# A change to a kernel

A Trainium2 kernel in raw Bass. Each change is traced through the code before it is run; then its result is given, and at the end why.

## The inputs

From the reference program:

~~~python
kernel_name = 'mk_decoder_preln_d1_seqx_r2_3ebc81'
~~~

The reference program's inputs, by name, type and shape:

~~~text
x: float32 [4, 2048, 512]
ctx_1024: float32 [4, 77, 512]
L0_attn_log_dt: float32 [64]
L0_attn_log_Lambda_real: float32 [64]
L0_attn_Lambda_imag: float32 [64]
L0_attn_V: complex64 [64, 64]
L0_attn_Vinv: complex64 [64, 64]
L0_xattn_Wq: float32 [512, 512]
L0_xattn_Wk: float32 [512, 512]
L0_xattn_Wv: float32 [512, 512]
L0_xattn_Wo: float32 [512, 512]
L0_ffn_W_exp: float32 [512, 2048]
L0_ffn_b_exp: float32 [2048]
L0_ffn_up_weights: float32 [11, 1024, 2, 2]
L0_ffn_up_bias: float32 [2048]
L0_ffn_down_weights: float32 [11, 1024, 2, 2]
L0_ffn_W_con: float32 [2048, 512]
L0_ffn_b_con: float32 [512]
L0_ffn_down_bias: float32 [512]
~~~

## The kernel

This version passes the check below. Parts that the changes do not touch are left out, as marked.

~~~python
import concourse.bass as bass
from concourse import mybir
from contextlib import ExitStack
import math
def decoder_layer(nc, x, ctxT, log_dt, log_re, lam_im, vt, vinv, wqT, wkT, wvT, woT, wexpT, bexp, upbias,
                  lo_up, lo_dn, hi_up, hi_dn, wcon, bcon, dbias, ident_in, out):
    F32, F32R, I32 = mybir.dt.float32, mybir.dt.float32r, mybir.dt.int32
    ALU = mybir.AluOpType
    ACT = mybir.ActivationFunctionType
    AX = mybir.AxisListType
    P = 128
    NB, S, D = x.shape
# ... lines 13 to 16 left out
    HD = D // NH
    KC = D // P
    HPC = P // HD
    CK = HPC * L
# ... lines 21 to 25 left out
    VW = [2 * HD, HPC * HD, HPC * HD]
    V_AT = [0, VW[0], VW[0] + VW[1], sum(VW)]
# ... lines 28 to 36 left out
    T = GT // P
    NG = NB * S // GT
# ... lines 39 to 82 left out
    ident = keep.put("ident", [P, P], F32)
# ... lines 84 to 198 left out
    X = r3.put("X", [P, 2 * T, D], F32)
# ... lines 200 to 210 left out
    xth, xtl = [t for _, t in sorted(xth, key=lambda v: v[0])], [t for _, t in sorted(xtl, key=lambda v: v[0])]
    U = nc.alloc_sbuf_tensor_at("U", [P, 4, GT], F32, offset=after_keep + 4 * T * D)
    before = spots[-1] + 8 * GT
# ... lines 214 to 229 left out
    G = [[nc.alloc_sbuf_tensor_at(f"G{q}_{c}", [P, GT], F32, offset=places[4 * c + q]) for c in range(HC)] for q in range(4)]
# ... lines 231 to 234 left out
    with ExitStack() as ctx:
        def sem(name):
            return ctx.enter_context(nc.semaphore(name))
        ps = ctx.enter_context(nc.psum_tensor("ps", [P, 8, 512], F32))
# ... lines 239 to 256 left out
        x_loaded, x1_stored = [sem(f"x_loaded{i}") for i in range(XS)], sem("x1_stored")
        ln_step, ln_var, ln_pow, ln_ready = sem("ln_step"), sem("ln_var"), sem("ln_pow"), sem("ln_ready")
        half_ready, xn1_ready = sem("half_ready"), sem("xn1_ready")
        t1_done, hi1_done, lo1_done = sem("t1_done"), sem("hi1_done"), sem("lo1_done")
        s5_done, x1_ready = sem("s5_done"), sem("x1_ready")
        x1_loaded, x2_stored = sem("x1_loaded"), sem("x2_stored")
        wq_loaded, wq_hi, wq_lo = sem("wq_loaded"), sem("wq_hi"), sem("wq_lo")
        wo_loaded, wo_hi, wo_lo = sem("wo_loaded"), sem("wo_hi"), sem("wo_lo")
        k_zero, v_zero, k_loaded, v_loaded = sem("k_zero"), sem("v_zero"), sem("k_loaded"), sem("v_loaded")
        p_zero = sem("p_zero")
        xn2_ready = sem("xn2_ready")
        pre_pe, pre_hi, pre_lo = sem("pre_pe"), sem("pre_hi"), sem("pre_lo")
        pe_slot, act_hi, dve_slot = sem("pe_slot"), sem("act_hi"), sem("dve_slot")
        s_done, top_ready, max_step, e_ready = sem("s_done"), sem("top_ready"), sem("max_step"), sem("e_ready")
        exp_ps, exp_done = sem("exp_ps"), sem("exp_done")
        sum_step, rinv_ready, p_ready = sem("sum_step"), sem("rinv_ready"), sem("p_ready")
        wc_loaded, wc_step, wc_ready = sem("wc_loaded"), sem("wc_step"), sem("wc_ready")
        wc_hi, wc_lo, wc_stored = sem("wc_hi"), sem("wc_lo"), sem("wc_stored")
        ob_loaded, ob_ready, out_stored = sem("ob_loaded"), sem("ob_ready"), sem("out_stored")
        x2_loaded = [sem(f"x2_loaded{i}") for i in range(2)]
        w_loaded = [sem(f"w_loaded{i}") for i in range(RING)]
        xn3_ready, x3_pe, x3_raw, x3_mix = sem("xn3_ready"), sem("x3_pe"), sem("x3_raw"), sem("x3_mix")
        x3_hi, x3_lo = sem("x3_hi"), sem("x3_lo")
        unit_done, first_copied, up_sum, gelu_done = sem("unit_done"), sem("first_copied"), sem("up_sum"), sem("gelu_done")
        mix_done, t1_mixed, t4_half, t4_mixed = sem("mix_done"), sem("t1_mixed"), sem("t4_half"), sem("t4_mixed")
        g_hi, g_lo = sem("g_hi"), sem("g_lo")
        xr_loaded, xr_ready, dn_sum, x_added, x_last = sem("xr_loaded"), sem("xr_ready"), sem("dn_sum"), sem("x_added"), sem("x_last")
        x_pre, last_half = sem("x_pre"), sem("last_half")
        LN_STEPS = 4
        HB = 2
        P_SLOT = {2: 0, 3: 4, 0: 14, 1: 21}
        O_SLOT = {2: 3, 3: 7, 0: 18, 1: 20}
# ... lines 289 to 301 stand in the diff
        SPLIT_ORDER = (B11, T3, T2, B21, B22, T4, T1)
        FIRST_ORDER = (B11, B21, T3, T2, T1, T4, B22)
        MIX_BEFORE = {B11: 0, B21: 0, B22: 0, T3: 1, T2: 2, T4: 3, T1: 4}
        X_SOURCE = {B11: 0, T2: 0, T1: 0, T3: 1, T4: 1, B21: 2, B22: 3}
        UP_BANK = {A11: 0, S2: 1, S3: 2, A12: 0, S1: 3, A22: 2, S4: 3}
        DN_BANK = {A11: 0, S2: 2, S3: 4, A12: 0, S1: 2, A22: 4, S4: 2}
        UP_SUMS = SUM_U2, SUM_U3, SUM_22, SUM_21, SUM_12 = range(5)
        GELU_11, GELU_22, GELU_21, GELU_12 = range(4)
        DN_SUMS = DN_U2, DN_U3, DN_11, DN_22, DN_21, DN_12 = range(6)
        TURN_AT = 12
        FIRST_TURN = 0, 1, 4, 5, 2, 3, 6, 7
        X_MIX_AT = 24, 28, 32, 37
        X_HI_AT = 25, 27, 30, 33, 35, 38, 40
        X_LO_AT = 26, 30, 34, 39, 42, 46, 48
        DN_AT = 29, 35, 40, 44, 51, 55
        unit = lambda p, n: 2 * UNITS * p + n + 1
        up_unit = lambda p, c, j: unit(p, PROD * c + j)
        dn_unit = lambda p, e: unit(p, UNITS + e)
        summed = lambda p, c, i: 5 * HC * p + 5 * c + i + 1
        gelued = lambda p, c, i: 4 * HC * p + 4 * c + i + 1
        dn_summed = lambda p, i: 6 * p + i + 1
        copied = lambda p, c: (HC + 1) * p + c + 1
        mixed = lambda p, c, o: 2 * HC * p + 2 * c + (1 if o == T3 else 2)
        split = lambda p, e: UNITS * p + e + 1
        x_split = lambda p, o: PROD * p + (SPLIT_ORDER if p else FIRST_ORDER).index(o) + 1
        def after(eng, s, n):
            if not (isinstance(n, int) and n == 0):
                eng.wait_ge(s, n)
        class Link:
            def __init__(self, eng, s, n=0):
                self.eng, self.s, self.n = eng, s, n
            def __call__(self, ins, meanwhile=None):
# ... lines 334 to 338 left out
        class Slots:
# ... lines 340 to 343 left out
            def done(self, ins, n):
                ins.then_inc(self.s, n - self.last)
                self.last = n
# ... lines 347 to 351 left out
        for h in range(HPC):
# ... lines 353 to 358 left out
        assert [(h, c) for h, _, _, c, _ in pieces] == [(0, 0), (1, 0), (1, 1), (2, 1), (3, 1), (3, 2), (3, 2)]
        def split3(pe, bank, parts, first=True, last=True, go_on=False):
            n = 3 * len(parts)
            i = 0
            for ah, al, bh, bl in parts:
                for a, b in ((ah, bh), (ah, bl), (al, bh)):
                    mm = pe.matmul(bank, a, b, start=first and i == 0, stop=last and i == n - 1, skip_group_check=go_on)
# ... lines 366 to 370 left out
        assert sum(PER_GROUP) == PIECES and len(PER_GROUP) == NG
# ... lines 372 to 374 left out
        group_end = lambda g: sum(PER_GROUP[:g + 1])
# ... lines 376 to 382 left out
        def _(sp):
# ... lines 384 to 387 left out
            sp.dma_start(ident[:, :], ident_in).then_inc(ident_loaded, 16)
# ... lines 389 to 502 left out
            def store_x2(g):
                sp.wait_ge(dve_slot, SLOTS * g + O_SLOT[3] + 1)
# ... lines 505 to 600 left out
        def _(pool):
# ... lines 602 to 604 left out
            def low_paths(w, up, loaded, ready, stages=range(1, LOS)):
                pool.wait_ge(loaded, 16)
                for s in stages:
# ... lines 608 to 615 left out
                    ins = nc.gpsimd.tensor_tensor(new, new, old, ALU.mult)
# ... lines 617 to 713 left out
            def norm(g, has):
                if not has(0):
                    return
                if has(1):
# ... lines 718 to 722 left out
                for t in range(T):
# ... lines 724 to 726 left out
                    for f in range(KC):
                        mul = nc.gpsimd.tensor_tensor(e[:, f], e[:, f], r[:, f].unsqueeze(2).broadcast_to([P, HPC, L]), ALU.mult)
# ... lines 729 to 768 left out
        def _(act):
            A = nc.scalar.activation
            col = lambda k: sm[:, k:k + 1]
            act.wait_ge(s5_dve, 1)
            A(col(13), col(12), ACT.Sin)
            A(col(14), col(12), ACT.Sin, scale=0.5).then_inc(s5_act, 1)
            def apply_tile(xs, xn, t):
                return A(xn[:, t, :], xs[:, t, :], ACT.Identity, bias=nmr[:, t:t + 1], scale=rstd[:, t:t + 1])
# ... lines 777 to 780 left out
            def apply1(g, tiles=range(T)):
                act.wait_ge(ln_ready, g + 1)
                after(act, t1_done, KC * g)
                for t in tiles:
                    pairs = xn1[:, t // 2 * 2 * D:(t // 2 + 1) * 2 * D].rearrange("p (b t n) -> p t b n", t=2, n=HS)
                    A(pairs[:, t % 2], xa[:, xslot(g), t, :].rearrange("p (b n) -> p b n", n=HS), ACT.Identity,
                      bias=nmr[:, t:t + 1], scale=rstd[:, t:t + 1]).then_inc(xn1_ready, 1)
            def hi1_piece(g, c):
                act.wait_ge(t1_done, KC * g + c + 1)
                A(xt1h[:, g % 2, c, :], ps[:, c, :], ACT.Copy).then_inc(hi1_done, 1)
# ... lines 791 to 793 left out
            for f in range(KC):
                act.wait_ge(kv_pe, f + 1)
                A(kth[:, f, :], ps[:, 4 + f, 0:NB * L], ACT.Copy).then_inc(kv_hi, 1)
            act.wait_ge(r_zero, 1)
            for k in range(NB):
# ... lines 799 to 801 left out
                for h in range(min(2, NB - k)):
                    half = slice(h * HS, (h + 1) * HS)
                    hi = A(rh[half, (k + h) * HS:(k + h + 1) * HS], ps[half, k, 0:HS], ACT.Copy, scale=2.0)
# ... lines 805 to 807 left out
                if k < VT:
                    act.wait_ge(kv_pe, KC + k + 1)
                    A(vsh[0:v_rows[k], k, :], ps[0:v_rows[k], 4 + k, :], ACT.Copy).then_inc(kv_hi, 1)
# ... lines 811 to 813 left out
            def piece_back(n):
                act.wait_ge(piece_pe, n + 1)
                bank = ps[:, 6 + n % 2, :]
                after(act, stage_out[n % STAGES], 16 * (n // STAGES))
                rows = 1 if BL <= n < UH or BH <= n < DL else P
                ins = A(stage[n % STAGES][0:rows, :], bank[0:rows], ACT.Copy)
# ... lines 820 to 823 left out
            def hi_pre(out, n):
                act.wait_ge(pre_pe, n + 1)
                A(out, ps[:, n % KC, :], ACT.Copy).then_inc(pre_hi, 1)
            act.wait_ge(tup_ready, 1)
            act.wait_ge(tdn_ready, 1)
            for g in range(NG):
                for c in range(KC):
# ... lines 831 to 835 left out
                    if g == NG - 2 and c == 1:
                        act.wait_ge(wq_loaded, 16)
                        act.wait_ge(x1_stored, 16 * (NG - 4))
                        A(wqh[:, :, :], wq_raw[:, :, :], ACT.Copy, scale=SCALE).then_inc(wq_hi, 1)
# ... lines 840 to 847 left out
                hi_pre(woh[:, c, :], KC + c)
                if c == 1:
                    apply2(1)
            def apply3(g, a=0, b=T):
                act.wait_ge(ln_ready, 2 * NG + g + 1)
                xs = X[:, g % 2 * T:(g % 2 + 1) * T]
                for t in range(a, b):
                    ins = apply_tile(xs, xs, t)
                if b == T:
                    ins.then_inc(xn3_ready, 1)
            def raw_x(p, i, bank, to=None):
                act.wait_ge(x3_pe, 8 * p + i + 1)
                if p:
                    act.wait_ge(t1_mixed, HC * (p - 1) + i + 1)
                to = i if to is None else to
                A(rawx[:, to // 2, to % 2, :], ps[:, bank, :], ACT.Copy).then_inc(x3_raw, 1)
            def hi_x3(p, o):
                act.wait_ge(x3_raw, 8 * p + (8 if p or o not in (B11, B21) else 4))
                after(act, x3_mix, 4 * p + MIX_BEFORE[o])
                A(xth[o][:, :, :], rawx[:, X_SOURCE[o]], ACT.Copy).then_inc(x3_hi, 1)
            def high_weights(n):
                act.wait_ge(wc_ready, n + 1)
                A(wc_h[:, :, :], wc_s[:, :, :], ACT.Copy).then_inc(wc_hi, 1)
            def load_table(func):
                act.wait_ge(half_ready, 1)
                A(unused[:, :], mhalf[:, 0:1], func)
            load_table(ACT.Exp)
            his = Slots(act_hi, HI_SLOTS)
            def attn_act(g, has):
                his.start()
                def hi(out, n):
                    act.wait_ge(pe_slot, SLOTS * g + n + 1)
# ... lines 880 to 886 stand in the diff
                            part = (pth[:, 0:KC], pth[:, KC:2 * KC], pt2[0:KT])[q]
                            hi(part[:, :, t * P:(t + 1) * P], P_SLOT[t] + q)
                def hi_x(c):
                    if has(1):
                        hi(xt2h[:, c, :], x_slot(g, c))
                def hi_v(f):
                    if has(-1):
                        hi(aoh[:, f, :], V_SLOT[f])
                def hi_q(o):
                    if has(1):
                        hi(qh[:, o, :], q_slot(g, o))
                def exp(t):
                    if has(0):
                        act.wait_ge(top_ready, T * g + t + 1)
                        for h in range(HB, HPC):
                            for f in range(KC):
                                at, j = h * KC + f, f * HPC + h
                                e = A(es[t % 2][:, f, h * L:(h + 1) * L], ps[:, h, f * LP:f * LP + L], ACT.Exp,
                                      bias=rmax[:, t % 2, at:at + 1], accum_out=rsum[:, t % 2, j:j + 1])
                        e.then_inc(exp_ps, 1)
                        if t == 0:
                            hi_p(3, -1, range(2, 3))
                        act.wait_ge(e_ready, T * g + t + 1)
                        e = es[t % 2][:, :, 0:HB * L]
                        A(e, e, ACT.Exp).then_inc(exp_done, 1)
                if g == 0:
                    exp(0)
                    for c in range(KC):
                        hi_x(c)
                    exp(1)
                    act.wait_ge(upb_ready, 1)
                    for i, out in enumerate(stage_out):
                        act.wait_ge(out, stage_turns(PIECES, i))
                    act.wait_ge(p_zero, 1)
                    hi_p(0, 0)
# ... lines 922 to 936 stand in the diff
                        raw_x(0, i, i, FIRST_TURN[i])
                hi_p(3, -1, range(2 if has(0) else 3))
                exp(0)
                if has(1):
                    apply2(g + 1)
                if g == NG:
                    act.wait_ge(x2_stored, 16 * (NG - 2))
                    act.wait_ge(wc_stored, 32 * NG)
# ... lines 945 to 950 stand in the diff
                hi_v(1)
                hi_x(1)
                if g == NG:
                    apply3(1, 2, T)
                hi_v(2)
                hi_v(3)
                if 2 <= g < NG - 1:
                    high_weights(g)
                if g == NG:
                    hi_x3(0, B21)
                    for i in range(4, 8):
                        raw_x(0, i, i - 4, FIRST_TURN[i])
                    load_table(ACT.Gelu)
# ... lines 964 to 970 stand in the diff
                hi_x(3)
                hi_p(1, 0)
# ... lines 973 to 978 stand in the diff
                    act.wait_ge(x2_stored, 16 * NG)
                dst = G[q][c][:, :]
                A(dst, dst if src is None else src, ACT.Gelu, bias=up_b[:, chunk:chunk + 1]).then_inc(gelu_done, 1)
            def hi_g(p, e):
                o, c = divmod(e, HC)
                if o in (B11, B21, B22):
                    act.wait_ge(gelu_done, gelued(p, c, {B11: GELU_11, B21: GELU_21, B22: GELU_22}[o]))
                    src = G[{B11: Q11, B21: Q21, B22: Q22}[o]][c][:, :]
                elif o in (T2, T3):
                    act.wait_ge(mix_done, mixed(p, c, o))
                    src = G[Q12][c][:, :] if o == T3 else rawx[:, c // 2, c % 2, :]
                else:
                    act.wait_ge(t1_mixed if o == T1 else t4_mixed, HC * p + c + 1)
                    src = G[Q11 if o == T1 else Q21][c][:, :]
                if e >= GR:
                    act.wait_ge(unit_done, dn_unit(p, e - GR))
                elif p:
                    act.wait_ge(unit_done, unit(p, -1))
                A(gh[e % GR][:, :], src, ACT.Copy).then_inc(g_hi, 1)
            for p in range(NP):
                more = p < NP - 1
                for c in range(HC):
                    act.wait_ge(unit_done, up_unit(p, c, A11))
                    if c >= 2:
                        act.wait_ge(up_sum, summed(p, c - 2, SUM_12))
                    elif c:
                        after(act, x_last, p)
                    else:
                        after(act, x_added, 2 * p)
                    A(U[:, 2 - 2 * (c % 2)], ps[:, 4 * (c % 2) + UP_BANK[A11], :], ACT.Copy).then_inc(first_copied, 1)
                    act.wait_ge(unit_done, up_unit(p, c, A12))
                    gelu(p, c, Q11, GELU_11, c, ps[:, 4 * (c % 2) + UP_BANK[A12], :])
# ... lines 1011 to 1021 left out
                for e in range(GR, UNITS):
# ... lines 1023 to 1025 left out
                    if e == HC - 1 + GR:
                        act.wait_ge(unit_done, dn_unit(p, HC - 1))
                        act.wait_ge(up_sum, summed(p, HC - 1, SUM_12))
                        A(U[:, 0:2], ps[:, DN_BANK[A11]:DN_BANK[A11] + 2, :], ACT.Copy).then_inc(first_copied, 1)
# ... lines 1030 to 1035 left out
        def _(dve):
# ... lines 1037 to 1039 left out
            def exp(k, w, to):
                x, n, r, p, two = (sm[:, j:j + w] for j in (k, 20, 22, 24, 26))
                link(V.tensor_scalar(x, x, EXP_MAX, -EXP_MAX, ALU.min, ALU.max))
                link(V.tensor_scalar(n, x, 1.0 / math.log(2.0), MAGIC, ALU.mult, ALU.add))
                link(V.tensor_scalar(n, n, MAGIC, None, ALU.subtract))
                V.tensor_scalar(two.bitcast(I32), n, 127.0, 2.0 ** 23, ALU.add, ALU.mult)
                link(V.scalar_tensor_tensor(r, n, -LN2_HI, x, ALU.mult, ALU.add))
                link(V.scalar_tensor_tensor(r, n, -LN2_LO, r, ALU.mult, ALU.add))
                link(V.tensor_scalar(p, r, EXP_SERIES[0], None, ALU.mult))
                for c in EXP_SERIES[1:]:
                    link(V.scalar_tensor_tensor(p, p, c, r, ALU.add, ALU.mult))
                link(V.scalar_tensor_tensor(sm[:, to:to + w], p, 1.0, two, ALU.add, ALU.mult))
            dve.wait_ge(s5_loaded, 80)
            exp(0, 2, 3)
# ... lines 1054 to 1061 left out
            exp(5, 1, 6)
# ... lines 1063 to 1103 left out
            def bit_masks():
                dve.wait_ge(ident_loaded, 16)
                V.tensor_reduce(same[:, :], ident[:, :].rearrange("p (c l) -> p l c", l=LG), AX.X, ALU.add)
                for b in range(HIS):
                    cols = ident[:, :].rearrange("p (a v r) -> p v a r", v=2, r=LG << b)
# ... lines 1109 to 1142 left out
            def spread2(g, tiles):
                if tiles[0] == 0:
                    dve.wait_ge(x1_loaded, 16 * g + 16)
                ins = spread(x1[:, g % 4], tiles)
                if tiles[-1] == T - 1:
                    ins.then_inc(ln_step, 1)
# ... lines 1149 to 1153 left out
            for g in range(NG):
# ... lines 1155 to 1173 left out
                if g == NG - 2:
                    dve.wait_ge(wq_hi, 1)
                    V.scalar_tensor_tensor(wql[:, :, :], wq_raw[:, :, :], SCALE, raw(wqh[:, :, :]), ALU.mult, ALU.subtract).then_inc(wq_lo, 1)
                    spread2(0, range(T))
                    moments2(0)
            spread2(1, range(T))
# ... lines 1180 to 1183 left out
                dve.wait_ge(x2_loaded[g % 2], 16 * (g // 2) + 16)
                spread(X[:, g % 2 * T:(g % 2 + 1) * T], range(T)).then_inc(ln_step, 1)
            def mix_weights(n):
                link = Link(dve, wc_step, 2 * n)
                two = lambda o, a, b, op: V.tensor_tensor(wc_s[:, o], wc_s[:, a], wc_s[:, b], op)
                dve.wait_ge(wc_loaded, 32 * (n + 1))
                link(two(S1, S3, A22, ALU.add))
                two(S3, A11, S3, ALU.subtract)
                link(two(S2, S1, A11, ALU.subtract))
                two(S4, A12, S2, ALU.subtract)
                V.tensor_scalar(wc_s[:, A22], wc_s[:, A22], -1.0, None, ALU.mult).then_inc(wc_ready, 1)
            def low_weights(n, part):
                dve.wait_ge(wc_hi, n + 1)
                ops = slice(0, 4) if part == 0 else slice(4, PROD)
                sub(wc_s[:, ops], wc_s[:, ops], wc_h[:, ops]).then_inc(wc_lo, 1)
            def mix_x(p, i):
                rx = lambda o, a, b, op: V.tensor_tensor(rawx[:, o], rawx[:, a], rawx[:, b], op).then_inc(x3_mix, 1)
                dve.wait_ge(x3_raw, 8 * p + 8)
                if i == 0:
                    rx(1, 3, 1, ALU.subtract)
                    return
                dve.wait_ge(x3_mix, 4 * p + i)
                dve.wait_ge(x3_lo, x_split(p, (B11, T3, T2)[i - 1]))
                if i == 1:
                    rx(0, 1, 0, ALU.add)
                elif i == 2:
                    rx(1, 0, 2, ALU.subtract)
                else:
                    rx(0, 3, 0, ALU.subtract)
            def lo_x3(p, o):
                dve.wait_ge(x3_hi, x_split(p, o))
                sub(xtl[o][:, :, :], rawx[:, X_SOURCE[o]], xth[o][:, :, :]).then_inc(x3_lo, 1)
            los = Slots(dve_slot, SLOTS)
# ... lines 1217 to 1223 stand in the diff
                    los.done(sub(out, bank, hi), n)
                def lo_p(t, d):
                    if has(d):
                        for q, part, high in ((0, ptl[:, 0:KC], pth[:, 0:KC]), (1, ptl[:, KC:2 * KC], pth[:, KC:2 * KC]),
                                              (2, pt2[KB:KB + KT], pt2[0:KT])):
                            tok = slice(t * P, (t + 1) * P)
                            lo(part[:, :, tok], high[:, :, tok], P_SLOT[t] + q)
                def lo_x(c):
                    if has(1):
                        lo(xt2l[:, c, :], xt2h[:, c, :], x_slot(g, c))
                def lo_v(f):
                    if has(-1):
                        lo(aol[:, f, :], aoh[:, f, :], V_SLOT[f])
                def lo_q(o):
                    if has(1):
                        lo(ql[:, o, :], qh[:, o, :], q_slot(g, o))
                def residual(t, d):
                    if has(d):
                        dve.wait_ge(pe_slot, SLOTS * g + O_SLOT[t] + 1)
                        xs = x1[:, (g + d + 4) % 4, t, :]
                        los.done(V.tensor_tensor(xs, xs, ps[:, 4 + O_SLOT[t] % 4, :], ALU.add), O_SLOT[t])
                def shift(t):
                    if not has(0):
                        return
                    n = T * g + t
                    sc = ps[:, 0:HPC, 0:KC * LP].rearrange("p h (f k) -> p h f k", k=LP)[:, :, :, 0:L]
                    mx = rmax[:, t % 2, :].rearrange("p (h f) -> p h f", f=KC)
                    dve.wait_ge(s_done, n + 1)
                    V.tensor_reduce(mx[:, HB:], sc[:, HB:], AX.X, ALU.max, negate=True).then_inc(top_ready, 1)
                    V.tensor_reduce(mx[:, 0:HB], sc[:, 0:HB], AX.X, ALU.max).then_inc(max_step, 1)
                    dve.wait_ge(max_step, n + 1)
                    V.tensor_tensor(es[t % 2][:, :, 0:HB * L].rearrange("p f (h k) -> p h f k", k=L), sc[:, 0:HB],
                                    mx[:, 0:HB].unsqueeze(3).broadcast_to([P, HB, KC, L]), ALU.subtract).then_inc(e_ready, 1)
                def sums(t):
                    if not has(0):
                        return
                    n = T * g + t
                    dve.wait_ge(exp_done, n + 1)
                    V.tensor_reduce(rsum[:, t % 2, :].rearrange("p (f h) -> p f h", f=KC)[:, :, 0:HB],
                                    es[t % 2][:, :, 0:HB * L].rearrange("p f (h k) -> p f h k", k=L), AX.X, ALU.add).then_inc(sum_step, 1)
                    dve.wait_ge(sum_step, n + 1)
                    dve.wait_ge(exp_ps, n + 1)
# ... lines 1266 to 1290 stand in the diff
                    moments2(g + 1)
                residual(2, -2)
                if g == NG:
                    spread3(1)
                if g == NG + 1:
                    mix_x(0, 3)
# ... lines 1297 to 1305 stand in the diff
                    spread3(0)
                sums(0)
                if g == NG:
                    moments(2 * NG + 1)
                residual(3, -2)
                if g == NG:
                    lo_x3(0, B11)
                if g == NG + 1:
# ... lines 1314 to 1324 stand in the diff
                lo_v(1)
                lo_x(1)
                lo_v(2)
                lo_v(3)
                if g == NG:
# ... lines 1330 to 1336 stand in the diff
                    moments(2 * NG)
                lo_x(2)
                residual(0, -1)
                if g == NG - 1:
                    low_weights(g, 0)
                if g == NG:
                    mix_x(0, 1)
                    lo_x3(0, T3)
                    lo_x3(0, T2)
                sums(2)
                if g == NG - 1:
                    low_weights(g, 1)
                lo_x(3)
                residual(1, -1)
                if g == NG:
                    mix_x(0, 2)
                if g == NG - 1:
                    shift(3)
# ... lines 1355 to 1361 stand in the diff
                    low_weights(g, 0)
                sums(3)
                if 0 <= g < NG - 1:
# ... lines 1365 to 1371 stand in the diff
            add = lambda o, a, b: V.tensor_tensor(o, a, b, ALU.add)
            def lo_g(p, e):
                o, c = divmod(e, HC)
                src = {B11: G[Q11], B21: G[Q21], B22: G[Q22], T3: G[Q12], T1: G[Q11], T4: G[Q21]}
                src = rawx[:, c // 2, c % 2, :] if o == T2 else src[o][c][:, :]
                dve.wait_ge(g_hi, split(p, e))
                sub(gl[e % GR][:, :], src, gh[e % GR][:, :]).then_inc(g_lo, 1)
            def last_adds(p):
                xs = X[:, T:2 * T, 0:HW]
                dve.wait_ge(xr_ready, 2 * p + 2)
                add(xs, xs, U[:, 0:2].rearrange("p a (t n) -> p (a t) n", n=HW)).then_inc(x_pre, 1)
                dve.wait_ge(x_pre, 1)
                for h in range(2):
                    if h == 0:
                        dve.wait_ge(last_half, 1)
                    else:
                        dve.wait_ge(unit_done, unit(p, 2 * UNITS - 1))
                    xs = X[:, T + 2 * h:T + 2 * h + 2, 0:HW]
                    add(xs, xs, ps[:, DN_BANK[S4] + h, :].rearrange("p (t n) -> p t n", n=HW)).then_inc(x_last, 1)
            def dn_add(p, i):
                two = lambda b: ps[:, b:b + 2, :]
                if p == NP - 1 and i == DN_12:
                    dve.wait_ge(dn_sum, dn_summed(p, DN_21))
                    last_adds(p)
                    return
                dve.wait_ge(unit_done, dn_unit(p, HC * {DN_U2: S2, DN_U3: S3, DN_22: S1, DN_11: A12, DN_21: A22, DN_12: S4}[i] + HC - 1))
                u2, u3 = U[:, 0:2], U[:, 2:4]
                if i == DN_U2:
                    dve.wait_ge(first_copied, copied(p, HC))
                    ins = add(u2, two(DN_BANK[S2]), u2)
                elif i == DN_U3:
                    dve.wait_ge(dn_sum, dn_summed(p, DN_U2))
# ... lines 1404 to 1505 left out
        def _(pe):
            def two(bank, a, b, c, d):
                pe.matmul(bank, a, b, start=True, stop=False)
                return pe.matmul(bank, c, d, start=False, stop=True)
# ... lines 1510 to 1537 left out
            def t1(g):
                for h in range(2):
                    pe.wait_ge(xn1_ready, T * g + 2 * h + 2)
                    for b in range(2 * KC):
# ... lines 1542 to 1544 left out
                        mm = pe.transpose(ps[:, c, at:at + P], xn1[:, (h * 2 * KC + b) * P:(h * 2 * KC + b + 1) * P], ident[:, :])
# ... lines 1546 to 1560 left out
            def piece(n):
                after(pe, piece_act, max(n - 1, 0))
                bank = ps[:, 6 + n % 2, :]
                if n < BL:
# ... lines 1565 to 1569 left out
                    mm = pe.matmul(bank, tup[:, c * P:(c + 1) * P], xu[:, c, :], start=True, stop=True)
                elif n < UH:
                    if n == BL:
                        pe.wait_ge(bias_loaded, 32)
                    for i in range(4):
                        c = 4 * (n - BL) + i
                        mm = pe.matmul(bank[0:1, i * P:(i + 1) * P], be[:, c:c + 1], tup[:, c * P:(c + 1) * P], start=True, stop=True)
                elif n < DH:
# ... lines 1578 to 1582 left out
                    for i in range(KC):
                        cols = slice(i * P, (i + 1) * P)
                        mm = pe.matmul(bank[:, cols], xg[:, j, cols], mq[0][:, j, :], start=True, stop=True)
                elif n < BH:
# ... lines 1587 to 1591 left out
                    mm = pe.matmul(bank, mq[1][:, j, :], yg[:, j, :], start=True, stop=True)
                elif n < DL:
                    if n == BH:
                        pe.wait_ge(bg_loaded, 16)
                    for i in range(4):
                        j = 4 * (n - BH) + i
                        mm = pe.matmul(bank[0:1, i * P:(i + 1) * P], bg[:, j:j + 1], mq[0][:, j, :], start=True, stop=True)
                else:
# ... lines 1600 to 1604 left out
                    mm = pe.matmul(bank, tdn[:, c * P:(c + 1) * P], yd[:, c, :], start=True, stop=True)
                mm.then_inc(piece_pe, 1)
            def turn2(bank, c):
                for t in range(T):
                    mm = pe.transpose(bank[:, t * P:(t + 1) * P], xn2[:, t, c * P:(c + 1) * P], ident[:, :])
                return mm
            def query(bank, o):
                cols = slice(o * P, (o + 1) * P)
                return split3(pe, bank, [(wqh[:, k, cols], wql[:, k, cols], xt2h[:, k, :], xt2l[:, k, :]) for k in range(KC)])
# ... lines 1614 to 1635 left out
            def turn3(p, i, bank):
                pe.wait_ge(xn3_ready, 2 * p + (2 if p else 1 + i // 2 % 2))
                grp, f = i // 2 % 2, i // 4 * 2 + i % 2
                for t in range(T):
                    mm = pe.transpose(ps[:, bank, t * P:(t + 1) * P], X[:, grp * T + t, f * P:(f + 1) * P], ident[:, :])
                mm.then_inc(x3_pe, 1)
            slots = Slots(pe_slot, SLOTS)
            def attn_pe(g, has):
                slots.start()
                def bank(n):
# ... lines 1646 to 1652 left out
                def scores(t):
                    if not has(0):
# ... lines 1655 to 1666 left out
                    for f in range(KC):
                        cols = slice(f * LP, (f + 1) * LP)
                        for i, (q, k) in enumerate(((q_hi, kh), (q_hi, kl), (q_lo, kh))):
                            for h in range(HPC):
# ... lines 1671 to 1673 left out
                def turn_p(t, d):
                    if not has(d):
                        return
                    pe.wait_ge(p_ready, T * g + T * d + t + 1)
                    for q in range(3):
                        b = bank(P_SLOT[t] + q)
                        for j in range(4):
                            keys = es[t % 2][:, j, q * P:min(q * P + P, CKP)]
                            mm = pe.transpose(b[0:keys.shape[1], j * P:(j + 1) * P], keys, ident[:, :])
                        slots.done(mm, P_SLOT[t] + q)
                def turn_x(c):
                    if not has(1):
                        return
                    if c == 0:
                        pe.wait_ge(xn2_ready, g + 2)
                    slots.done(turn2(bank(x_slot(g, c)), c), x_slot(g, c))
                def values(f):
                    if not has(-1):
                        return
                    if f == 0:
                        pe.wait_ge(dve_slot, SLOTS * g + P_SLOT[3] + 3)
                        pe.wait_ge(v_loaded, (g + GB - 1) // GB * 16 * 2 * len(pieces))
                    b = bank(V_SLOT[f])
                    passes = [(c, v, pt[:, KC * c + f, :]) for c in (1, 0) for v, pt in ((vh, pth), (vh, ptl), (vl, pth))]
                    passes[3:3] = [(2, v, pt2[:, f, :]) for v in (vh, vl)]
                    passes.append(passes.pop(1))
                    for i, (c, v, pt) in enumerate(passes):
                        mm = pe.matmul(b[0:VW[c]], v[:, f, V_AT[c]:V_AT[c + 1]], pt,
                                       start=(i == 0), stop=(i == len(passes) - 1))
                    slots.done(mm, V_SLOT[f])
                def project(t, d):
                    if not has(d):
                        return
                    if t == 0:
                        pe.wait_ge(dve_slot, SLOTS * g + V_SLOT[-1] + 1)
                        pe.wait_ge(wo_lo, 1)
                    tok = slice(t * P, (t + 1) * P)
                    slots.done(split3(pe, bank(O_SLOT[t]), [(aoh[:, f, tok], aol[:, f, tok], woh[:, f, :], wol[:, f, :])
                                                            for f in range(KC)]), O_SLOT[t])
                def turn_q(os):
                    if has(1):
# ... lines 1715 to 1725 stand in the diff
                    turn_p(1, 0)
                    scores(3)
                    turn_q(range(1, KC))
                    return
                turn_p(2, -1)
                project(2, -2)
                if g == NG:
                    pe.wait_ge(e_ready, T * NG)
                    pe.wait_ge(exp_ps, T * NG)
                    for i in range(4):
                        turn3(0, FIRST_TURN[i], i)
# ... lines 1737 to 1742 stand in the diff
                values(1)
                turn_x(1)
                values(2)
                values(3)
                if g == NG:
                    for i in range(4):
                        pe.wait_ge(x3_raw, i + 1)
                        turn3(0, FIRST_TURN[4 + i], i)
                turn_p(0, 0)
                scores(2)
                turn_x(2)
                project(0, -1)
                turn_x(3)
                project(1, -1)
                turn_p(1, 0)
                scores(3)
                turn_q(range(KC))
            attn_loop(pe, attn_pe)
            def weights(p, n):
                b = n // WB
                if n % WB == 0:
                    pe.wait_ge(w_loaded[b % RING], 16 * ((UNITS * p + b) // RING + 1))
                w = ring[:, b % RING, n % WB]
                return w[:, 0], w[:, 1]
            def up(p, c, j):
                wh, wl = weights(p, PROD * c + j)
                if c == 0:
                    pe.wait_ge(x3_lo, x_split(p, j))
                if j == A12:
                    pe.wait_ge(first_copied, copied(p, c))
                elif j == A22:
                    pe.wait_ge(up_sum, summed(p, c, SUM_U3))
# ... lines 1775 to 1781 left out
                elif p == 0:
                    if c == 0:
                        pe.wait_ge(x3_raw, 8)
                    else:
                        pe.wait_ge(dve_slot, SLOTS * (NG + 1) + O_SLOT[3] + 1)
# ... lines 1787 to 1792 left out
                bank = ps[:, 4 * (c % 2) + UP_BANK[j], :]
                split3(pe, bank, [(wh[:, k * P:(k + 1) * P], wl[:, k * P:(k + 1) * P], xth[j][:, k, :], xtl[j][:, k, :]) for k in range(2)],
# ... lines 1795 to 1852 left out
    return np.concatenate(out, axis=1)
# ... lines 1854 to 1898 left out
~~~

## The check

Each version is built for the chip and then run in the instruction-level simulator with its race detector on. The run must end, and the outputs must be finite and agree with the reference within bounds. A version can fail by a data race, a semaphore race, a deadlock, NaN or inf, wrong values, a read of memory that it has not written, or a refusal by the build. The simulator fills memory that was never written with NaN and refuses most reads of bytes that still belong to an earlier tile.

## Change 1, to the kernel above

~~~diff
--- before.py
+++ after.py
@@ -289,13 +289,13 @@
         X_SLOT = (9, 11, 17, 19)
         V_SLOT = (8, 10, 12, 13)
         Q_SLOT = 24
-        FIRST_X, FIRST_Q = (8, 9, 10, 11), (17, 24, 25, 27)
+        FIRST_X, FIRST_Q = (8, 10, 11, 12), (20, 24, 25, 27)
         x_slot = lambda g, c: X_SLOT[c] if g else FIRST_X[c]
         q_slot = lambda g, o: Q_SLOT + o if g else FIRST_Q[o]
         FIRST_SLOTS = FIRST_X + FIRST_Q + tuple(P_SLOT[t] + q for t in range(2) for q in range(3))
         SLOT_GROUP = [-1] * 3 + [-2] + [-1] * 3 + [-2] + [-1, 1, -1, 1, -1, -1] + [0] * 3 + [1, -1, 1, -1] + [0] * 3 + [1] * 4
         SLOTS, HI_SLOTS = 28, 24
-        hi_slot = lambda n: n - sum(o < n for o in O_SLOT.values())
+        hi_slot = lambda g, n: n - sum(o < n for o in O_SLOT.values()) if g else n - 4
         A11, S2, A12, S3, S1, A22, S4 = range(PROD)
         B11, T2, B21, T3, T1, T4, B22 = range(PROD)
         Q11, Q12, Q21, Q22 = range(4)
@@ -880,7 +880,7 @@
                     bank = ps[:, 4 + n % 4, :]
                     if len(out.shape) == 3:
                         bank = bank[0:out.shape[0]].rearrange("p (j n) -> p j n", j=4)
-                    his.done(A(out, bank, ACT.Copy), hi_slot(n))
+                    his.done(A(out, bank, ACT.Copy), hi_slot(g, n))
                 def hi_p(t, d, qs=range(3)):
                     if has(d):
                         for q in qs:
@@ -922,15 +922,15 @@
                     exp(2)
                     hi_q(0)
                     hi_p(1, 0)
+                    exp(3)
                     hi_q(1)
-                    exp(3)
                     hi_q(2)
                     hi_q(3)
-                    high_weights(0)
+                    return
+                hi_p(2, -1)
+                if g == 1:
                     act.wait_ge(wo_loaded, 16)
                     A(woh[:, :, :], wo_raw[:, :, :], ACT.Copy).then_inc(wo_hi, 1)
-                    return
-                hi_p(2, -1)
                 if g == NG:
                     apply3(0)
                     for i in range(4):
@@ -945,6 +945,8 @@
                     hi_x3(0, B11)
                 hi_v(0)
                 hi_x(0)
+                if g == 1:
+                    high_weights(0)
                 if g == NG:
                     apply3(1, 0, 2)
                 exp(1)
@@ -964,7 +966,7 @@
                     for o in FIRST_ORDER[2:]:
                         hi_x3(0, o)
                 hi_p(0, 0)
-                if g in (1, NG - 1):
+                if g == NG - 1:
                     high_weights(g)
                 hi_x(2)
                 exp(2)
@@ -973,6 +975,8 @@
                 exp(3)
                 for o in range(KC):
                     hi_q(o)
+                    if g == 1 and o == 0:
+                        high_weights(1)
             attn_loop(act, attn_act)
             def gelu(p, c, q, i, chunk, src=None):
                 if p == 0 and c == HC - 2 and i == 0:
@@ -1217,7 +1221,7 @@
             def attn_dve(g, has):
                 los.start()
                 def lo(out, hi, n):
-                    dve.wait_ge(act_hi, HI_SLOTS * g + hi_slot(n) + 1)
+                    dve.wait_ge(act_hi, HI_SLOTS * g + hi_slot(g, n) + 1)
                     bank = ps[:, 4 + n % 4, :]
                     if len(out.shape) == 3:
                         bank = bank[0:out.shape[0]].rearrange("p (j n) -> p j n", j=4)
@@ -1266,25 +1270,28 @@
                     V.reciprocal(rinv[:, t % 2, :], rsum[:, t % 2, :]).then_inc(rinv_ready, 1)
                 if g == 0:
                     shift(0)
+                    spread2(2, range(0, 2))
                     sums(0)
+                    lo_x(0)
                     shift(1)
-                    for c in range(KC):
+                    for c in range(1, KC):
                         lo_x(c)
                     sums(1)
+                    spread2(2, range(2, T))
                     shift(2)
                     for i, out in enumerate(stage_out):
                         dve.wait_ge(out, stage_turns(PIECES, i))
                     dve.wait_ge(p_zero, 1)
                     lo_p(0, 0)
-                    mix_weights(0)
                     sums(2)
                     lo_q(0)
+                    shift(3)
                     lo_p(1, 0)
-                    shift(3)
+                    sums(3)
                     lo_q(1)
                     lo_q(2)
+                    mix_weights(0)
                     lo_q(3)
-                    sums(3)
                     return
                 lo_p(2, -1)
                 if has(1) and g > 1:
@@ -1297,9 +1304,6 @@
                     lo_x3(0, T1)
                 shift(0)
                 if g == 1:
-                    low_weights(0, 0)
-                    low_weights(0, 1)
-                    spread2(2, range(T))
                     moments2(2)
                 lo_p(3, -1)
                 if g == NG - 1:
@@ -1314,11 +1318,11 @@
                     lo_x3(0, T4)
                     lo_x3(0, B22)
                 shift(1)
+                lo_v(0)
+                lo_x(0)
                 if g == 1:
                     dve.wait_ge(wo_hi, 1)
                     sub(wol[:, :, :], wo_raw[:, :, :], woh[:, :, :]).then_inc(wo_lo, 1)
-                lo_v(0)
-                lo_x(0)
                 if 2 <= g < NG:
                     mix_weights(g)
                 sums(1)
@@ -1330,7 +1334,8 @@
                     lo_x3(0, B21)
                     mix_x(0, 0)
                 if g == 1:
-                    mix_weights(g)
+                    low_weights(0, 0)
+                    low_weights(0, 1)
                 lo_p(0, 0)
                 shift(2)
                 if g == NG - 1:
@@ -1355,7 +1360,9 @@
                 lo_p(1, 0)
                 if not (g == NG - 1):
                     shift(3)
-                if has(2):
+                if g == 1:
+                    mix_weights(g)
+                if has(2) and g > 1:
                     spread2(g + 2, range(0, 3))
                 lo_q(0)
                 if 0 <= g < NG - 1:
@@ -1365,7 +1372,7 @@
                     low_weights(g, 1)
                 lo_q(1)
                 if has(2):
-                    spread2(g + 2, range(3, T))
+                    spread2(g + 2, range(3 if g > 1 else 0, T))
                 lo_q(2)
                 lo_q(3)
             attn_loop(dve, attn_dve)
@@ -1715,11 +1722,17 @@
                         pe.wait_ge(dve_slot, SLOTS * g + x_slot(g, 3) + 1)
                         for o in os:
                             slots.done(query(bank(q_slot(g, o)), o), q_slot(g, o))
+                def keep_clock(b, n):
+                    for _ in range(n):
+                        pe.matmul(ps[:, b, 0:P], ident[:, :], ident[:, :], start=True, stop=True)
                 if g == 0:
                     scores(0)
-                    for c in range(KC):
+                    for c in range(KC - 1):
                         turn_x(c)
+                    keep_clock(5, 4)
                     scores(1)
+                    turn_x(KC - 1)
+                    keep_clock(5, 13)
                     turn_p(0, 0)
                     scores(2)
                     turn_q(range(1))
@@ -1737,6 +1750,8 @@
                 scores(0)
                 turn_p(3, -1)
                 project(3, -2)
+                if g == 1:
+                    keep_clock(7, 7)
                 scores(1)
                 values(0)
                 turn_x(0)
~~~

### Trace

1. Hunks in order.
- FIRST_X/FIRST_Q: step-0 slots become 8, 10, 11, 12 and 20, 24, 25, 27. hi_slot takes g and gives n-4 at g=0. Touches banks 4+n%4, pe_slot, act_hi, dve_slot.
- ACT hi(): passes g.
- ACT g=0: exp(3) moves before hi_q(1); high_weights(0) and the woh copy leave. The copy lands at g=1 after hi_p(2,-1).
- ACT g=1: high_weights(0) after hi_x(0); high_weights(1) after hi_q(0).
- DVE lo(): passes g.
- DVE g=0: spread2(2) is brought in as two parts; lo_x(0) goes before shift(1); shift(3), sums(3) and mix_weights(0) move.
- DVE g=1: low_weights(0), the wol subtraction, mix_weights(1) and spread2(3) move.
- PE: keep_clock on bank 5 (4, then 13 matmuls) at g=0 and on bank 7 (7) at g=1; turn_x(3) after scores(1).

2. Do the slot counters stay monotone? ACT at g=0 runs n = 8, 10, 11, 12, 14, 15, 16, 20, 21, 22, 23, 24, 25, 27. hi_slot gives 4, 6, 7, 8, 10, 11, 12, 16, 17, 18, 19, 20, 21, 23. All are distinct and rising. The last is 23, as the old 27-4 gave, so step 1 starts from the same base of 24. DVE lo waits for hi_slot(0,8)+1 = 5 for x(0) and 24 for q(3), matching `his.done`. PE and DVE use raw n in the same order and end at 27. Slots.start is left out, but the end value is unchanged. Slot 20 is also O_SLOT[1]; project has no group at g=0, so there is no second user there.

3. Banks at g=0: 8→4, 10→6, 11→7, 12→4, 14→6, 15→7, 16→4, 20→4, 21→5, 22→6, 23→7, 24→4, 25→5, 27→7. New reuse is 12 after 8, 16 after 12, 20 after 16 and 24 after 20. The waits in bank() are left out; FIRST_SLOTS carries the new tuple, so no fault can be read from the printed part.

4. Can step 0 lock up? PE: scores(0), x0, x1, x2, scores(1), x3. ACT: exp(0), then hi_x(0..3), stopping at hi_x(3) until pe_slot is 13. scores(1) needs banks 0-3 freed by exp(0) and shift(0), both earlier. turn_x(3) needs lo_x(0); DVE runs it before shift(1), and it waits only for act_hi 5. Had lo_x(0) stayed after shift(1) it would still follow s_done 2, which precedes turn_x(3). shift(1) is fed by scores(1). turn_p(0,0) needs sums(0), already issued, and lo_x(1..3) for banks 6, 7 and 4; those need ACT hi_x(3), fed by turn_x(3). No cycle.

5. Later part: PE turn_p(0,0), scores(2), q0, turn_p(1,0), scores(3), q1..q3. ACT hi_p(0), exp(2), hi_q(0), hi_p(1), exp(3), hi_q(1). DVE lo_p(0), sums(2), lo_q(0), shift(3), lo_p(1), sums(3), lo_q(1). shift(3) waits s_done 4; scores(3) follows turn_p(1,0), whose slots 21, 22, 23 need nothing later than lo_p(0). exp(3) needs top_ready and e_ready from shift(3). sums(3) needs exp(3), which now precedes hi_q(1). Slot 25 in bank 5 needs lo_p(1,0), reached after shift(3). It drains.

6. Does the early shift(3) overwrite es[1] while turn_p(1,0) reads it? Its write follows `dve.wait_ge(s_done, n + 1)`, set by scores(3), later on PE. The Trainium skill (tensor engine) says MATMULs start and complete in program order, so the transposes have read es[1]. rmax[1] was read by exp(1), covered by sums(1)'s exp_done and exp_ps waits. exp(3) rewrites rsum[1] only after top_ready 4, which DVE issues after sums(1). sums(3) rewrites rinv[1] after lo_p(1,0), hence after p_ready 2 and the Pool read.

7. keep_clock(5,·): do any readers of bank 5 remain? In step 0 no slot before 21 maps to it. Scores use banks 0-3, and pieces use 6 and 7. Key/value evacuations from ps[:, 4 + f] belong to the set-up. The matmuls have no wait, yet PE issues them after turn_x(0)'s `pe.wait_ge(xn2_ready, g + 2)`, which needs apply2(1), and that ACT call comes after the kv copies. The first-phase DVE readers are in left-out lines; the printed phase loop precedes `spread2(1, range(T))`, which feeds apply2(1). Slot 21 overwrites the bank from the same engine. The output is 128 fp32 columns with fp32 ident operands loaded long before; legal.

8. keep_clock(7,7) at g=1: the last bank 7 user is slot 27, q(3) of step 0, read by hi_q(3) and lo_q(3). Slots 3 and 7 have no group, because project(·,-2) is empty at g=1. scores(0) of g=1 consumes ql for all f, and ql[3] is what lo_q(3) writes while reading bank 7. The exact wait is left out, but scores(0) must have it to be correct and stands before keep_clock. Slots 0-2 and 4-6 use banks 4-6. The next bank 7 user is slot 11, on PE. No reader meets the dummy writes.

9. spread2(2) in step 0: the wait is x1_loaded 48. Could SP issue that load only after weight stores? The SP loop is left out. x1 has four slots and slot 2 is fresh; no printed line ties it to wc. The two parts cover tiles 0-1 and 2..T-1, with one ln_step increment, and no other ln_step increment lies between them and moments2(2). The preceding moments2(1) is earlier on DVE. At g=1, `range(3 if g > 1 else 0, T)` gives all tiles, and the first part is skipped, so each tile is covered once.

10. Weights: mix_weights(0) raises wc_ready to 1 late in step 0. ACT high_weights(0) at g=1 then gives wc_hi 1. DVE low_weights(0,·) waits for it after lo_x(0) and before lo_p(0,0). ACT reaches it after hi_x(0), needing only PE x0; no cycle. Then mix_weights(1) waits wc_loaded 64, for which SP needs both wc_lo increments, now given earlier in that step. It follows shift(3), so ACT exp(3) and hi_q(0) proceed, high_weights(1) runs, and low_weights(1,0) after lo_q(0) waits wc_hi 2. Order 0, 1 is kept, and g=NG-1 keeps its own call.

11. wo: ACT writes woh at g=1 after hi_p(2,-1). hi_pre also filled woh in the set-up; any step-0 reader is now further behind. DVE waits wo_hi after lo_x(0). PE's `pe.wait_ge(wo_lo, 1)` stands in project(0,-1), after turn_x(2). values and turn_x(0), which DVE needs first, precede it. It closes.

12. Weighing: no printed line yields a fault. Riskiest is the unguarded keep_clock: bank 5 rests on the xn2_ready wait, bank 7 on scores(0) needing lo_q(3). Remaining risk lies in left-out lines: bank(), SP's x1 load order, and any other caller of hi_slot. The forecast is a pass.

Verdict before the run: it passes the check (chance of passing: 84 in 100).

### Result

The version passed the check. It also gave the right result on a Trainium2 chip.

## Why change 1 passed

A near version failed with a data race:

~~~text
PsumBankConflict: PSUM bank conflict (core 0): DVE READ(ps) and the earlier PE WRITE(ps) both use PSUM bank 3, partitions 0-31, and nothing orders them: the earlier instruction is PE instruction #1346 and engine DVE is only synchronized with PE instructions through #1328.
Prior Instruction I-15043 :  PE Matmult out=[dt.float32@ps_set+1920:[[4096, 128], [1, 128]]] in=[dt.float32@ident_49_set:[[128, 128], [1, 128]], dt.float32@ident_49_set:[[128, 128], [1, 128]]] start_tensor_calc=True stop_tensor_calc=True tile_size=(128, 128) tile_position=(0, 0) 
[cut]
~~~

From that version to this one (the hunks that bear on the fault; 6 others are left out):

~~~diff
--- before.py
+++ after.py
@@ -1722,14 +1723,15 @@
                         for o in os:
                             slots.done(query(bank(q_slot(g, o)), o), q_slot(g, o))
-                def keep_clock(n):
+                def keep_clock(b, n):
                     for _ in range(n):
-                        pe.matmul(ps[:, HPC - 1, 3 * P:4 * P], ident[:, :], ident[:, :], start=True, stop=True)
+                        pe.matmul(ps[:, b, 0:P], ident[:, :], ident[:, :], start=True, stop=True)
                 if g == 0:
                     scores(0)
-                    for c in range(KC):
+                    for c in range(KC - 1):
                         turn_x(c)
-                    keep_clock(4)
+                    keep_clock(5, 4)
                     scores(1)
-                    keep_clock(13)
+                    turn_x(KC - 1)
+                    keep_clock(5, 13)
                     turn_p(0, 0)
                     scores(2)
@@ -1750,5 +1752,5 @@
                 project(3, -2)
                 if g == 1:
-                    keep_clock(7)
+                    keep_clock(7, 7)
                 scores(1)
                 values(0)
~~~

`keep_clock` could most easily have broken: its matmuls carry no wait, so each target bank must have no reader left. The passing form writes `ps[:, b, 0:P]` with b = 5 in step 0 and b = 7 in step 1.

No step-0 slot before 21 maps to bank 5. Bank 7 was last read for slot 27, and its next user is slot 11, also on PE. The call stands after `scores(0)`, whose wait for q is left out.

The near version wrote `ps[:, HPC - 1, 3 * P:4 * P]`. That offset is 3*512 + 384 = 1920, the `ps_set+1920` of the message, with `ident` as both operands. Bank 3 holds scores. `shift` and `exp` read them after `s_done` or `top_ready`, and neither covers a later dummy matmul.

DVE was synchronized with PE through #1328, while the write was #1346. The gap of 18 fits sixteen transposes of `turn_x`, so the pair is likely the first `keep_clock(4)` against a read in `shift(0)`. The message does not name the calls.

The deciding rule is in the message and the Trainium skill's PSUM page: two engines on one bank and quadrant must be ordered, even at other columns.

The trace in hindsight. Step 7, with step 8, decided it: both ask who still reads the banks of the unguarded matmuls. Step 4 has one false clause: for banks 6, 7 and 4, "those need ACT hi_x(3)". `lo_x(1)` waits for `act_hi` 7 and `lo_x(2)` for 8, before `hi_x(3)`; only `lo_x(3)` needs 9. The absence of a cycle stands.

Step 8's "must have it to be correct" is a guess about the left-out wait in `scores`. Steps 3, 7, 9 and 10 also rest in part on left-out lines: `bank()`, the set-up readers on DVE, and SP's loads. The pass settles for the simulator the bank reuse, the `x1_loaded` and `wc_loaded` order and the remaining callers of `hi_slot`. The chip's right result is reported separately.

To carry over. When filler matmuls without waits are added to PE, check for every engine that the target bank's last read or write is already ordered before them and that no other engine reads or writes it until a waited-for PE write follows. Unused columns of a bank that others still read give no protection.
